# A change to a kernel

A Trainium2 kernel in raw Bass for eight cores. Each change is traced through the code before it is run; then its result is given, and at the end why.

## The inputs

From the reference program:

~~~python
kernel_name = 'mk_sandwich_d1_jaxref_2048_fb4429'
def setup_inputs(seed: int = 0):
    np.random.seed(seed)
    _w = jnp.asarray
    def _L0_attn_setup():
        import jax, jax.numpy as jnp
        import numpy as np
        DIM = 2048
        HEADS = 32
        WINDOW = 8
        B = 4
        N = 197
        def _local_mask(w, n):
            i = jnp.arange(n)[:, None]
            j = jnp.arange(n)[None, :]
            d = jnp.abs(i - j).astype(jnp.float32)
            in_win = (j >= i - w) & (j < i + w)
            return jnp.where(in_win, (w - d / 2.0) / w, 0.0)
        key = jax.random.key(seed)
        k1, k2, k3, k4 = jax.random.split(key, 4)
        x = jax.random.normal(k1, (B, N, DIM), dtype=jnp.float32)
        qkv_w = jax.random.normal(k2, (3 * DIM, DIM), dtype=jnp.float32) * 0.02
        proj_w = jax.random.normal(k3, (DIM, DIM), dtype=jnp.float32) * 0.02
        proj_b = jax.random.normal(k4, (DIM,), dtype=jnp.float32) * 0.02
        return {'x': x, 'qkv_w': qkv_w, 'proj_w': proj_w, 'proj_b': proj_b}
    _L0_attn_in = _L0_attn_setup()
    def _L0_ffn_setup():
        import jax, jax.numpy as jnp
        import numpy as np
        D_IN = 2048
        D_OUT = 2048
        EPS = 1e-05
        key = jax.random.key(seed)
        k_x, k_w = jax.random.split(key)
        x = jax.random.normal(k_x, (8, 2048, D_IN), dtype=jnp.float32)
        weight = jax.random.normal(k_w, (D_OUT, D_IN), dtype=jnp.float32)
        gamma = jnp.ones((D_OUT,), dtype=jnp.float32)
        beta = jnp.zeros((D_OUT,), dtype=jnp.float32)
        ln_weight = jnp.ones((D_IN,), dtype=jnp.float32)
        ln_bias = jnp.zeros((D_IN,), dtype=jnp.float32)
        return {'x': x, 'weight': weight, 'gamma': gamma, 'beta': beta, 'ln_weight': ln_weight, 'ln_bias': ln_bias}
    _L0_ffn_in = _L0_ffn_setup()
    _d = {
        "L0_attn_x": _L0_attn_in["x"],
        "L0_attn_qkv_w": _L0_attn_in["qkv_w"],
        "L0_attn_proj_w": _L0_attn_in["proj_w"],
        "L0_attn_proj_b": _L0_attn_in["proj_b"],
        "L0_ffn_weight": _L0_ffn_in["weight"],
        "L0_ffn_gamma": _L0_ffn_in["gamma"],
        "L0_ffn_beta": _L0_ffn_in["beta"],
        "L0_ffn_ln_weight": _L0_ffn_in["ln_weight"],
        "L0_ffn_ln_bias": _L0_ffn_in["ln_bias"],
    }
    _x0 = _d["L0_attn_x"]
    _d["L0_attn_x"] = jax.random.normal(jax.random.fold_in(jax.random.key(seed), 1), (1, 8192, 2048), dtype=_x0.dtype)
    del _x0
    return _d
~~~

## The kernel

This version passes the check below. Parts that the changes do not touch are left out, as marked.

~~~python
import numpy as np
import ml_dtypes
import concourse.bass as bass
import concourse.mybir as mybir
from concourse.bass_utils import run_bass_kernel_spmd
F32 = mybir.dt.float32
BF16 = mybir.dt.bfloat16
FP8 = mybir.dt.float8e4
U8 = mybir.dt.uint8
AF = mybir.ActivationFunctionType
ALU = mybir.AluOpType
AX = mybir.AxisListType
D = 2048
HD = 64
NCORES = 8
OWN = 1024
HALO = 8
NT = 8
TOK = OWN + 2 * HALO
# ... lines 20 to 22 left out
BAND = WRAP + 16
# ... lines 24 to 28 left out
NB = 512
HALFW = 8 * NB
FULLW = 16 * NB
VROW = 8 * 128
V_ITEMS = ([(0, vt) for vt in range(8)] + [(0, 8)] + [(1, vt) for vt in range(8)]
           + [(2, vt) for vt in range(8)] + [(2, 8)] + [(3, vt) for vt in range(8)])
STEPS = 64
ACT_APPLIES = (0, 5, 7)
LEAD = 1
FFN0 = 1 + NT - LEAD
# ... lines 39 to 44 stand in the diff
        self.sem = nc.alloc_semaphore(name)
        self.n = 0
    def on(self, inst):
        self.n += 1
        inst.then_inc(self.sem, 1)
        return self.n
def build_program():
    nc = bass.Bass("TRN2", target_bir_lowering=False)
    x_hbm = nc.dram_tensor("x_shard", [OWN + 2 * HALO, D], F32, kind="ExternalInput").ap()
    qk_strips = nc.dram_tensor("qk_strips", [32, 128, 16, 128], F32, kind="ExternalInput").ap()
    v_w = nc.dram_tensor("v_w", [4, 4, 128, 4 * NB], F32, kind="ExternalInput").ap()
    proj_wt = nc.dram_tensor("proj_wt", [4, 4, 128, 4 * NB], F32, kind="ExternalInput").ap()
# ... lines 57 to 65 left out
    def sem(name):
        return nc.alloc_semaphore(name)
    base = (nc.sbuf_base + 63) // 64 * 64
    at_small = base
    at_attn = at_small + 2624
# ... lines 71 to 74 left out
    at_f = at_v + 16 * VROW * 2
    size_f = 69760
    nc.alloc_sbuf_tensor("arena", [128, at_f + size_f - nc.sbuf_base], U8)
    def place(name, cols, dtype, at, rows=128):
        return nc.alloc_sbuf_tensor_at(name, [rows, cols], dtype, offset=at)
    ident = place("identb", 128, BF16, at_small)
    tst = place("tst", NT * 16, F32, at_small + 512)
    amaxc = place("amaxc", 32, F32, at_small + 1024)
    bnst = place("bnst", 9 * 24, F32, at_small + 1152)
    mv = place("mv", 9 * 4, F32, at_small + 2016)
    soft = place("soft", 48, F32, at_small + 2176)
    scalev = place("scalev", 1, F32, at_small + 2368)
    colmax = place("colmax", 1, F32, at_small + 2400)
    srow = place("srow", 1, F32, at_small + 2432, rows=1)
    epsv = place("epsv", 1, F32, at_small + 2464)
    eps2 = place("eps2", 1, F32, at_small + 2496)
# ... lines 91 to 98 stand in the diff
    xbuf4 = place("xbuf4", D, F32, at_f + 40960)
    xhalo = place("xhalo", D, F32, at_f + 51840, rows=2 * HALO)
    lnbf = place("lnbf", 2 * D, BF16, at_wp + 24576)
    lnT = place("lnT", 16 * TOK, BF16, at_lnT)
    VTOK = place("VTOK", 16 * VROW, BF16, at_v)
    Wf = place("Wf", 16 * VROW * 2, FP8, at_v)
    fwstage = place("fwstage", 2 * HS, F32, at_f)
    wbf = place("wbf", 4 * D, BF16, at_f + 8192)
# ... lines 107 to 109 left out
    VH = place("VH", D, BF16, at_f + 36352, rows=2 * HALO)
    wrapb = place("wrapb", NT * WRAP, BF16, at_f + 40448)
    KTz = place("KTz", 4 * TOK, BF16, at_f + 40960)
    vhal = place("vhal", NB, F32, at_f + 49280, rows=64)
# ... lines 114 to 120 left out
    junk = place("junk", D, BF16, at_f + 65536)
# ... lines 122 to 125 left out
    gam = place("gam", D, F32, at_wp)
    bet = place("bet", D, F32, at_wp + 8192)
# ... lines 128 to 130 left out
    xnT4 = attnT[:].rearrange("p (m c s) -> p m s c", c=128, s=4)
# ... lines 132 to 135 left out
    banks = [nc.alloc_psum_tensor(f"bank{i}", [128, NB], F32) for i in range(8)]
    vbanks = banks[0:4]
    tpx = [banks[4][:].bitcast(BF16), banks[5][:].bitcast(BF16)]
    qkbanks = banks[0:3]
    sbanks = banks[3:5]
    obanks = [banks[5], banks[6]]
    mbanks = [banks[7], banks[2], banks[0], banks[1], banks[3], banks[4], banks[5], banks[6]]
    ident_in_sem = sem("ident_in")
    consts = sem("consts")
    var_ready = sem("x_var_ready")
# ... lines 146 to 151 stand in the diff
    tx_v = sem("x_evacuated_v")
    tx_s = sem("x_evacuated_s")
    vq_in = [sem(f"v_w_quarter_in{i}") for i in range(4)]
    vw_in = [sem(f"v_w_in{ng}") for ng in range(1, 4)]
    tile_mm = sem("v_tile_mm")
    v_evv = sem("v_evacuated_v")
    v_evs = sem("v_evacuated_s")
    v_half = sem("v_halos_half_copied")
    d_clear = sem("d_cleared")
    vb_in = [sem(f"v_shifted_in{i}") for i in range(3)]
    def xs(u):
        slot = (u - 1) % 5
        if u == 0:
            return xhalo[:]
        return xbuf[:, slot * D:(slot + 1) * D] if slot < 3 else (xbuf3 if slot == 3 else xbuf4)[:]
    def x_rows(u):
        return 2 * HALO if u == 0 else 128
# ... lines 169 to 175 left out
    def x_evac(u, half):
        src = tpx[half].rearrange("p (k c) -> p k c", c=128)
        parts = [(0, 0, 8), (8, 8 + OWN, 8)] if u == 0 else [(0, 8 + 128 * (u - 1), 128)]
        return [(lnT3[:, half * 8:(half + 1) * 8, do:do + wd], src[:, :, so:so + wd]) for so, do, wd in parts]
    def v_evac(n):
        ng, vt = V_ITEMS[n]
# ... lines 182 to 199 left out
    centred = sem("centred")
# ... lines 201 to 241 left out
    def done_groups(G, half):
        return [n for n in range(5 * STEPS // 4) if step(G) and (16 * n + 15) // 10 == 2 * G + half]
# ... lines 244 to 246 left out
    def fw_strip(i):
        return ffn_wt[(i // 2) * 128:(i // 2 + 1) * 128, (i % 2) * HS:(i % 2 + 1) * HS]
    def fw_slot(i):
        return fwstage[:, (i % 2) * HS:(i % 2 + 1) * HS]
    def fw_sign(i):
        return Wf[:, (i // 2) * 2 * VROW + (i % 2) * HS:(i // 2) * 2 * VROW + (i % 2 + 1) * HS]
    lead = [("p", t_, ng) for t_, ng in ((0, 0), (0, 1), (1, 0), (1, 1), (2, 0), (2, 1), (0, 2), (1, 2), (2, 2), (0, 3))]
    rest = [("p", t_, ng) for t_ in range(LEAD, NT) for ng in range(4) if ("p", t_, ng) not in lead]
    ffn = [("f", t_, ng) for t_ in range(NT) for ng in range(4)]
    order = lead + rest + ffn
    gidx = {g: i for i, g in enumerate(order)}
    early = [(i, kc) for i in range(4) for kc in range(14)] + [(i, 14) for i in range(4)]
# ... lines 259 to 262 left out
    bank_mm = sem("t_bank_mm")
    evacd = sem("t_evacd")
# ... lines 265 to 283 left out
    y_in = [sem("t_y_in0"), sem("t_y_in1")]
    f_made = sem("t_f_made")
    last_made = sem("t_last_made")
    last_sq = sem("t_last_sq")
    last_y = sem("t_last_y")
    last_mean = sem("t_last_mean")
    last_centred = sem("t_last_centred")
    last_out = sem("t_last_out")
    f_sq = sem("t_f_sq")
    f_bias = sem("t_f_bias")
# ... lines 294 to 299 stand in the diff
    s_own = Count(nc, "s_own")
    def sc(t_, i, n=1):
        return tst[:, t_ * 16 + i:t_ * 16 + i + n]
    def at(t_):
        return abuf[:, (t_ % 3) * D:(t_ % 3 + 1) * D]
    def xb(t_):
        return xnb[:, (t_ % 2) * D:(t_ % 2 + 1) * D]
    def xt(t_):
# ... lines 308 to 312 left out
    def ft(t_):
        return fbuf[:, (t_ % 3) * D:(t_ % 3 + 1) * D]
    def yt(t_):
        return ybuf[:, (t_ % 2) * D:(t_ % 2 + 1) * D]
    def bank(i):
        return mbanks[i % NBANK][:]
    def block(ap, ng):
        return ap[:, ng * NB:(ng + 1) * NB]
# ... lines 321 to 323 left out
    def job(j):
        return 0 <= j < NT
    with nc.Block() as blk:
        @blk.sync
        def _(q):
            q.dma_start(out=xhalo[0:8, :], in_=x_hbm[0:8, :]).then_inc(x_in[0], 16)
            q.dma_start(out=xhalo[8:16, :], in_=x_hbm[OWN + HALO:OWN + 2 * HALO, :]).then_inc(x_in[0], 16)
# ... lines 331 to 341 left out
            def shift_v(ph):
                if ph >= 3:
                    q.wait_ge(o_mm, 2 * (ph - 2))
                done, to = vb_in[ph % 3], VB4[:, ph % 3]
                for a in range(4):
                    q.dma_start(out=to[32 * a + 16:32 * a + 32], in_=VTOK4[32 * a + 16:32 * a + 32, ph]).then_inc(done, 16)
                for a in range(3):
                    q.dma_start(out=to[32 * a:32 * a + 16], in_=VTOK4[32 * a + 32:32 * a + 48, ph]).then_inc(done, 16)
                q.dma_start(out=to[96:112, 0:7, :], in_=VTOK4[0:16, ph, 1:8, :]).then_inc(done, 16)
                q.dma_start(out=to[96:112, 7, :], in_=VH3[:, ph, :]).then_inc(done, 16)
# ... lines 352 to 364 left out
            def turn(j):
                q.wait_ge(xn_blk, j + 1)
                for a in range(2):
                    for b in range(4):
                        to, of = word_blocks(j, a, b)
                        q.dma_start(out=to, in_=of).then_inc(xn_low[j], 16)
            def load_y(t_):
                q.wait_ge(y_out, 16 * (t_ + 1))
                if t_ >= 2:
                    q.wait_ge(out_made, t_ - 1)
                q.dma_start(out=yt(t_), in_=y_hbm[128 * t_:128 * t_ + 128, :]).then_inc(y_in[t_ % 2], 16)
# ... lines 376 to 382 left out
            q.wait_ge(bank_mm, gidx[("p", NT - 1, 0)] + 1)
            q.dma_start(out=gam[:], in_=bias_bc[1]).then_inc(gb_in[0], 16)
            q.dma_start(out=bet[:], in_=bias_bc[2]).then_inc(gb_in[1], 16)
            turn(4)
            q.wait_ge(bank_mm, gidx[("p", NT - 1, 3)] + 1)
# ... lines 388 to 393 left out
            for t_ in range(3, NT):
                load_y(t_)
            for ng in range(4):
                q.wait_ge(out_made, NT + ng)
                q.dma_start(out=block(out_hbm[OWN - 128:OWN, :], ng), in_=block(ft(NT - 1), ng)).then_inc(last_out, 16)
            q.wait_ge(last_out, 64)
        @blk.gpsimd
        def _(g_):
# ... lines 402 to 408 stand in the diff
            def load_v(ng):
                g_.dma_start(out=vwbf[:, (ng % 2) * FULLW:(ng % 2 + 1) * FULLW].rearrange("p (q c) -> p q c", q=4),
                             in_=v_w[ng].rearrange("q p c -> p q c")).then_inc(vw_in[ng - 1], 16)
            def load_strip(n):
                if n >= 4:
                    g_.wait_ge(group_mm, 5 * (n // 2 - 1))
                g_.dma_start(out=wslot(n), in_=qk_strips[n // 2 + 16 * (n % 2)].rearrange("p k c -> p (k c)")
                             ).then_inc(qk_in[n % 4], 16)
            def load_proj(ng):
                g_.dma_start(out=Wp[:, ng * FULLW:(ng + 1) * FULLW].rearrange("p (q c) -> p q c", q=4),
                             in_=proj_wt[ng].rearrange("q p c -> p q c")).then_inc(wp_in[ng], 16)
            def wrap(H):
                g_.wait_ge(masked, H + 1)
                first = g_own.on(g_.tensor_add(ws4(H), ts4(H)[:, :, :, 0:WRAP], four(wrapb, H, WRAP)))
                g_.wait_ge(g_own.sem, first)
                g_.tensor_add(ws4(H)[:, :, :, 0:16], ws4(H)[:, :, :, 0:16], ts4(H)[:, :, :, WRAP:BAND]).then_inc(wrapped, 1)
# ... lines 425 to 437 left out
            g_.memset(Dm[:], 0.0).then_inc(d_clear, 1)
            g_.wait_ge(tile_mm, 9)
# ... lines 440 to 442 left out
            g_.wait_ge(tile_mm, 17)
# ... lines 444 to 448 left out
            g_.wait_ge(mask_in[1], 16)
            def centre(H):
                g_.wait_ge(maxed, H + 1)
                g_.tensor_add(ws3(H), ws3(H), each(neg_max(H))).then_inc(centred, 1)
            def norm(H):
                g_.wait_ge(recip, H + 1)
                if H >= 2:
                    g_.wait_ge(turned, H - 1)
                g_.tensor_mul(pns(H).rearrange("p (u c) -> p u c", c=WRAP), ws3(H), each(rtotal(H))).then_inc(normed, 1)
# ... lines 458 to 467 left out
            g_.wait_ge(group_mm, 75)
            g_.dma_start(out=lnw[:], in_=lnwb_bc[0]).then_inc(lnp_in[0], 16)
            g_.dma_start(out=lnb[:], in_=lnwb_bc[1]).then_inc(lnp_in[1], 16)
            wrap(PAIRS - 2)
            centre(PAIRS - 2)
            g_.wait_ge(group_mm, 5 * STEPS // 4)
# ... lines 474 to 477 left out
            g_.dma_start(out=xre[:], in_=x_hbm[HALO:HALO + 128, :]).then_inc(xre_in, 16)
            centre(PAIRS - 1)
            norm(PAIRS - 1)
            def xn_high_blocks(c):
                g_.wait_ge(xn_blk, c + 1)
                for a in range(2, 4):
                    for b in range(4):
                        to, of = word_blocks(c, a, b)
                        g_.dma_start(out=to, in_=of).then_inc(xn_high[c], 16)
            def store_y(j):
                g_.dma_start(out=y_hbm[128 * j:128 * j + 128, :], in_=at(j)).then_inc(y_out, 16)
            for s_ in range(1, SLOTS + 1):
                j, c = s_ - 1, s_ - 2
                if job(j - 1):
                    g_.wait_ge(xre_in, 16 * min(j + 1, NT))
                    if j >= 2:
                        g_.wait_ge(y_out, 16 * (j - 1))
                    store_y(j - 1)
                if s_ == 3:
                    g_.wait_ge(col_max, 1)
                    g_.tensor_reduce(srow[0:1, :], colmax[:], axis=AX.C, op=ALU.max).then_inc(all_max, 1)
                if job(c):
                    xn_high_blocks(c)
                if job(j):
                    g_.wait_ge(y_made, j + 1)
                    if j + 1 < NT:
                        g_.dma_start(out=xre[:], in_=x_hbm[HALO + 128 * (j + 1):HALO + 128 * (j + 2), :]
                                     ).then_inc(xre_in, 16)
                u = s_ - FFN0 - 1
                if 0 <= u < NT - 1:
                    g_.wait_ge(out_made, u + 1)
                    g_.dma_start(out=out_hbm[128 * u:128 * u + 128, :], in_=ft(u)).then_inc(out_done[u % 3], 16)
            for i in range(3):
                g_.wait_ge(out_done[i], 16 * len(range(i, NT - 1, 3)))
        @blk.tensor
        def _(t):
            def x_transposes(u):
                t.wait_ge(*x_applied(u))
                rows = x_rows(u)
                for half in range(2):
                    if u:
                        t.wait_ge(tx_v if half == 0 else tx_s, u)
                    for k8 in range(8):
                        kc = half * 8 + k8
                        last = t.transpose(tpx[half][:, k8 * 128:k8 * 128 + rows],
                                           ls(u)[0:rows, kc * 128:(kc + 1) * 128], ident[0:rows, 0:rows])
                    last.then_inc(half_tx, 1)
# ... lines 525 to 527 left out
            def v_part(n, i):
                v_tile(n, 4 * i, 4 * i + 4)
            def v_tile(n, k0, k1):
# ... lines 531 to 539 left out
                for kc in range(k0, k1):
                    last = t.matmul(vbanks[n % 4][:], lnT[:, kc * TOK + 128 * vt:kc * TOK + 128 * vt + 128],
                                    vwbf[:, (ng % 2) * FULLW + kc * NB:(ng % 2) * FULLW + (kc + 1) * NB],
                                    start=(kc == 0), stop=(kc == 15))
                if k1 == 16:
                    last.then_inc(tile_mm, 1)
            def v_halos(n):
# ... lines 547 to 551 left out
                for k8 in range(8):
                    for q in range(4):
                        kc = q // 2 * 8 + k8
                        last = t.matmul(vbanks[n % 4][32 * q:32 * q + 2 * HALO, :],
                                        lnT[:, kc * TOK + OWN:kc * TOK + OWN + 2 * HALO],
                                        vwbf[:, (q % 2) * FULLW + kc * NB:(q % 2) * FULLW + (kc + 1) * NB],
                                        start=(k8 == 0), stop=(k8 == 7))
                last.then_inc(tile_mm, 1)
            def qk(n0, n1):
                for n in range(n0, n1):
                    gg, kc = divmod(n, 16)
                    ph, gi = divmod(gg, 5)
                    is_k, c0, wd = groups[gi]
                    if kc == 0:
# ... lines 566 to 575 left out
                    last = t.matmul(qkbanks[gg % 3][:, 0:wd],
                                    wslot(2 * ph + is_k)[:, kc * 128:(kc + 1) * 128],
                                    lnT[:, kc * TOK + c0:kc * TOK + c0 + wd],
                                    start=(kc == 0), stop=(kc == 15))
                    if kc == 15:
                        last.then_inc(group_mm, 1)
            def scores_ready(H):
# ... lines 583 to 587 left out
                elif H == 0:
                    t.wait_ge(*v_evacuated(31))
            def scores(H):
                ph, b0 = H // 2, 4 * (H % 2)
                for i in range(4):
                    for a in range(4):
                        c0 = 128 * (b0 + i) + 32 * a
                        last = t.matmul(sbanks[H % 2][32 * a:32 * a + 32, 2 * BAND * i:2 * BAND * (i + 1)],
                                        qt(ph)[:, c0:c0 + 32], ktz(ph)[:, :, c0:c0 + BAND], start=True, stop=True)
                last.then_inc(score_mm, 1)
# ... lines 598 to 604 left out
            def values(H):
# ... lines 606 to 608 left out
                for i in range(4):
                    b = 4 * (H % 2) + i
                    for half, rows in ((0, VTOK4[:, ph, b, :]), (1, VB4[:, ph % 3, b, :])):
                        for h in range(2):
                            last = t.matmul(out[64 * h:64 * h + 64, i, :, 16 * half:16 * half + 16],
                                            rows[:, 64 * h:64 * h + 64],
                                            probs[:, :, 2 * i + h, 16 * half:16 * half + 16], start=True, stop=True)
                last.then_inc(o_mm, 1)
            def tail_mm(i, k0, k1):
                stage, t_, ng = order[i]
                for kc in range(k0, k1):
                    if i < 5 and kc in (0, 14, 15):
                        t.wait_ge(o_ev, 2 * max(kc + 1, 14))
                    if kc == 0:
                        if stage == "p" and t_ < 3:
                            t.wait_ge(wp_in[ng], 16)
                        if i >= NBANK:
                            t.wait_ge(evacd, i - NBANK + 1)
                        elif i == 1 or i == 3:
                            t.wait_ge(k_ev, 45 + k_through[i + 1])
                        elif i == 2:
                            t.wait_ge(q_ev, 32)
                        elif i == 7:
                            t.wait_ge(o_ev, PAIRS)
                        elif i == 4 or i == 5:
                            t.wait_ge(masked, PAIRS + i - 5)
                        elif i == 6:
                            t.wait_ge(o_ev, PAIRS - 1)
                    rhs = (Wp[:, (ng * 16 + kc) * NB:(ng * 16 + kc + 1) * NB] if stage == "p"
                           else Wf[:, kc * 2 * VROW + ng * NB:kc * 2 * VROW + (ng + 1) * NB])
                    lhs = attnT4[:, t_, kc, :] if stage == "p" else xnT4[:, 4 * t_ + kc // 4, kc % 4, :]
                    last = t.matmul(bank(i), lhs, rhs,
# ... lines 641 to 651 stand in the diff
            v_part(1, 1)
            v_part(2, 0)
            v_part(2, 1)
            x_transposes(4)
            v_part(0, 2)
            v_part(1, 2)
            v_part(2, 2)
            v_part(3, 0)
            v_part(3, 1)
            x_transposes(5)
            v_part(3, 2)
            v_part(0, 3)
            v_part(1, 3)
            v_part(2, 3)
            x_transposes(6)
            v_part(3, 3)
            v_tile(4, 0, 16)
            v_part(5, 0)
            v_part(5, 1)
            x_transposes(7)
            v_part(5, 2)
            v_part(5, 3)
            v_part(6, 0)
            x_transposes(8)
            v_part(6, 1)
            v_part(6, 2)
            v_part(7, 0)
            v_part(6, 3)
            v_part(7, 1)
            v_part(7, 2)
            v_part(7, 3)
# ... lines 683 to 710 left out
            def fill(n0, n1):
                for i, kc in early[n0:n1]:
                    tail_mm(i, kc, kc + 1)
# ... lines 714 to 729 left out
                tail_mm(i, 15, 16)
            for i in range(5, len(lead)):
                tail_mm(i, 0, 16)
            for s_ in range(1, SLOTS):
                stage, t_ = ("p", s_ - 1 + LEAD) if s_ < FFN0 else ("f", s_ - FFN0)
                if s_ == FFN0:
                    t.wait_ge(signed, 32)
                if stage == "f":
# ... lines 738 to 744 stand in the diff
            def x_copy(u):
                s.wait_ge(half_tx, 2 * u + 2)
                for dst, src in x_evac(u, 1):
                    last = s.copy(dst, src)
                last.then_inc(tx_s, 1)
            def v_copy(n):
                s.wait_ge(tile_mm, n + 1)
                if V_ITEMS[n][1] == 8:
                    if n > 8:
                        s.wait_ge(*v_evacuated(8))
                    for i in range(2):
                        s.copy(vhal[32 * i:32 * i + 2 * HALO, :],
                               vbanks[n % 4][64 + 32 * i:64 + 32 * i + 2 * HALO, :]).then_inc(v_half, 1)
# ... lines 758 to 760 left out
            def qk_copy(gg):
                ph, gi = divmod(gg, 5)
                is_k, c0, wd = groups[gi]
# ... lines 764 to 766 left out
                if is_k:
                    s.copy(ktz(ph)[0:64, 0, c0:c0 + wd], qkbanks[gg % 3][0:64, 0:wd])
                    s.copy(ktz(ph)[64:128, 1, c0:c0 + wd], qkbanks[gg % 3][64:128, 0:wd]).then_inc(k_ev, 1)
                else:
                    s.copy(qt(ph)[:, c0 - 8:c0 - 8 + wd], qkbanks[gg % 3][:, 0:wd]).then_inc(q_ev, 1)
# ... lines 772 to 776 left out
            def rstd(dst, src, n, ready, eps, scale=1.0):
                s.wait_ge(ready, n)
                s.wait_ge(s_own.sem, s_own.on(s.activation(dst, src, AF.Ln, bias=eps[:], scale=scale)))
# ... lines 780 to 782 left out
            def x_apply(u):
                rows = x_rows(u)
                s.wait_ge(var_ready, u + 1)
                s.wait_ge(s_own.sem, s_own.on(s.activation(mvc(u, 2)[0:rows], mvc(u, 1)[0:rows], AF.Ln,
                                                          bias=epsv[0:rows, :])))
                s.wait_ge(s_own.sem, s_own.on(s.activation(mvc(u, 2)[0:rows], mvc(u, 2)[0:rows], AF.Exp, scale=-0.5)))
                s.wait_ge(s_own.sem, s_own.on(s.activation(mvc(u, 3)[0:rows], mvc(u, 0)[0:rows], AF.Identity,
                                                          scale=mvc(u, 2)[0:rows])))
                if u >= 2:
                    s.wait_ge(half_tx, 2 * (u - 2) + 2)
                s.activation(ls(u)[0:rows, :], xs(u), AF.Identity, scale=mvc(u, 2)[0:rows],
                             bias=mvc(u, 3)[0:rows]).then_inc(applied_s, 1)
            s.wait_ge(consts, 3)
            s.activation(warm[:], warm[:], AF.Exp)
# ... lines 797 to 804 stand in the diff
            x_rstd(4)
            x_copy(4)
            x_apply(5)
            x_copy(5)
            x_rstd(6)
            v_copy(1)
            x_copy(6)
            v_copy(3)
            x_apply(7)
            x_rstd(8)
            x_copy(7)
            v_copy(5)
            x_copy(8)
# ... lines 818 to 822 left out
            def expo(H):
                s.wait_ge(centred, H + 1)
# ... lines 825 to 850 left out
            for n, strips in lead_strips.items():
                s.wait_ge(evacd, n + 1)
                for i in strips:
                    sign(i)
            for s_ in range(1, SLOTS + 1):
                todo = list(tail_strips(s_))
                j, u = s_ - 1, s_ - FFN0 - 1
                if job(j):
                    s.wait_ge(evacd, gidx[("p", j, 3)] + 1)
                    if j:
                        s.wait_ge(y_sq, j)
                    s.activation(junk[:], at(j), AF.Square, accum_out=sc(j, 4)).then_inc(a_sq, 1)
                if s_ == FFN0:
                    s.wait_ge(max_in, 16)
                    s.wait_ge(gb_in[0], 16)
                    s.activation(gam[:], gam[:], AF.Identity, scale=scalev[:]).then_inc(gam_scaled, 1)
                if 0 <= u < NT - 1:
                    s.wait_ge(f_made, u + 1)
                    if job(j):
                        s.wait_ge(a_sq, j + 1)
                    elif j == NT:
# ... lines 872 to 874 left out
                    s.activation(junk[:], ft(u), AF.Square, accum_out=sc(u, 14)).then_inc(f_sq, 1)
                if job(j):
# ... lines 877 to 879 left out
                if 0 <= u < NT - 1:
                    rstd(sc(u, 14), sc(u, 14), u + 1, f_var, epsv).then_inc(f_rstd, 1)
                    s.wait_ge(f_bias, u + 1)
                    s.activation(ft(u), ft(u), AF.Identity, bias=sc(u, 15), scale=sc(u, 14)).then_inc(f_normed, 1)
                if u == NT - 2:
                    s.wait_ge(f_sq, NT - 1)
                    for ng in range(4):
                        if ng == 3:
# ... lines 888 to 904 stand in the diff
                    s.wait_ge(y_made, j + 1)
                    s.wait_ge(a_sq, j + 1)
                    if job(u):
                        s.wait_ge(f_sq, u + 1)
                    s.activation(junk[:], at(j), AF.Square, accum_out=sc(j, 10)).then_inc(y_sq, 1)
                    rstd(sc(j, 12), sc(j, 12), j + 1, y_var, eps2, 1.0 + EPS).then_inc(y_rstd, 1)
        @blk.vector
        def _(v):
            def then(inst):
# ... lines 914 to 921 stand in the diff
                if u not in ACT_APPLIES:
                    v.bn_aggr(mvc(u, 0, 2)[0:rows], bnst[0:rows, 24 * u:24 * u + 24]).then_inc(var_ready, 1)
                    return
                then(v.bn_aggr(mvc(u, 0, 2)[0:rows], bnst[0:rows, 24 * u:24 * u + 24]))
                v.tensor_scalar(mvc(u, 0)[0:rows], mvc(u, 0)[0:rows], -1.0, None, ALU.mult).then_inc(var_ready, 1)
            def x_apply(u):
                if u >= 2:
                    v.wait_ge(half_tx, 2 * (u - 2) + 2)
                v.wait_ge(rstd_ready, len([i for i in range(u + 1) if i not in ACT_APPLIES]))
                v.tensor_scalar(ls(u), xs(u), mvc(u, 0), mvc(u, 2), ALU.subtract, ALU.mult).then_inc(applied_v, 1)
            def x_copy(u):
                v.wait_ge(half_tx, 2 * u + 1)
                for dst, src in x_evac(u, 0):
                    last = v.tensor_copy(dst, src)
                last.then_inc(tx_v, 1)
            def v_copy(n):
                ng, vt = V_ITEMS[n]
                v.wait_ge(tile_mm, n + 1)
                if vt == 8:
                    for i in range(2):
                        v.wait_ge(v_half, 2 * (n // 16) + i + 1)
                        rows = slice(32 * i, 32 * i + 2 * HALO)
                        last = v.tensor_add(VH[:, (ng + i) * NB:(ng + i + 1) * NB], vbanks[n % 4][rows, :], vhal[rows, :])
                    last.then_inc(v_evv, 1)
# ... lines 946 to 953 left out
                             four(maskm, H, BAND)).then_inc(masked, 1)
            def amax(i):
                v.wait_ge(fw_in[i % 2], 16 * (i // 2 + 1))
                v.reduce_max(amaxc[:, i:i + 1], fw_slot(i), axis=AX.X,
                             apply_absolute_value=True).then_inc(amaxed, 1)
            v.memset(epsv[:], EPS).then_inc(consts, 1)
            v.memset(eps2[:], EPS * EPS).then_inc(consts, 1)
            v.memset(warm[:], 0.0).then_inc(consts, 1)
# ... lines 962 to 972 stand in the diff
            x_copy(3)
            x_apply(4)
            x_stats(5)
            x_copy(4)
            x_stats(6)
            x_copy(5)
            x_apply(6)
# ... lines 980 to 982 left out
            x_copy(6)
            x_stats(8)
            v_copy(4)
            x_copy(7)
            x_apply(8)
            x_copy(8)
# ... lines 989 to 995 left out
            def top(H):
                v.wait_ge(wrapped, H + 1)
                v.reduce_max(neg_max(H), ws3(H), axis=AX.X, negate=True).then_inc(maxed, 1)
            def sums(H):
                v.wait_ge(exped, H + 1)
                then(v.reduce_sum(total(H), ws3(H), axis=AX.X))
                v.reciprocal(rtotal(H), total(H)).then_inc(recip, 1)
            def turn(H):
# ... lines 1004 to 1006 left out
                for a in range(4):
                    rows = slice(32 * a, 32 * a + 32)
                    last = v.transpose(dm(H)[rows, 256 * a:256 * a + 256], pns(H)[rows, :])
                last.then_inc(turned, 1)
# ... lines 1011 to 1031 left out
            def evac(t_, ng):
                i = gidx[("p", t_, ng)]
                v.wait_ge(bank_mm, i + 1)
                v.scalar_tensor_tensor(at(t_)[:, ng * NB:(ng + 1) * NB], bank(i), 1.0,
                                       projb[:, ng * NB:(ng + 1) * NB], ALU.mult, ALU.add,
                                       accum_out=sc(t_, ng)).then_inc(evacd, 1)
            def evac_ffn(t_, ng):
                i = gidx[("f", t_, ng)]
                if ng == 0 and t_ >= 3:
                    v.wait_ge(out_done[t_ % 3], 16 * (t_ // 3))
                v.wait_ge(bank_mm, i + 1)
                v.tensor_mul(ft(t_)[:, ng * NB:(ng + 1) * NB], bank(i),
                             gam[:, ng * NB:(ng + 1) * NB]).then_inc(evacd, 1)
            def stats_of(total_, squares, mean, var, sq_sem, n, var_sem):
                then(v.tensor_scalar(mean, total_, 1.0 / D, None, ALU.mult))
                then(v.tensor_mul(total_, mean, mean))
                v.wait_ge(sq_sem, n)
                v.tensor_scalar(var, squares, 1.0 / D, total_, ALU.mult, ALU.subtract).then_inc(var_sem, 1)
            v.wait_ge(projb_in, 16)
            for n, (stage, t_, ng) in enumerate(lead):
                evac(t_, ng)
                for i in lead_strips.get(n, ()):
                    amax(i)
            v.wait_ge(lnp_in[0], 16)
            v.wait_ge(lnp_in[1], 16)
            for s_ in range(1, SLOTS + 1):
                j, c, u, p = s_ - 1, s_ - 2, s_ - FFN0, s_ - FFN0 - 1
                def take(ng):
                    if s_ < FFN0:
                        if ng == 0 and s_ >= 3:
# ... lines 1062 to 1073 stand in the diff
                if job(c):
                    v.wait_ge(y_sq, c + 1)
                    then(v.scalar_tensor_tensor(ymid[:], at(c), sc(c, 11), lnw[:], ALU.subtract, ALU.mult))
                    v.wait_ge(y_rstd, c + 1)
                    v.scalar_tensor_tensor(xb(c), ymid[:], sc(c, 12), lnb[:], ALU.mult, ALU.add).then_inc(xn_made, 1)
                    if c == 0:
                        v.wait_ge(signed, 32)
                        v.wait_ge(amaxed, 32)
# ... lines 1082 to 1085 left out
                    v.transpose(xt(c).bitcast(F32).rearrange("p (k q s) -> p k s q", q=32, s=2),
                                xb(c).bitcast(F32).rearrange("p (k s q) -> p k s q", s=2, q=32)).then_inc(xn_blk, 1)
                if s_ == FFN0:
                    v.wait_ge(gam_scaled, 1)
                    v.wait_ge(gb_in[1], 16)
                if job(j):
                    v.wait_ge(evacd, gidx[("p", j, 3)] + 1)
                    then(v.reduce_sum(sc(j, 9), sc(j, 0, 4), axis=AX.X))
# ... lines 1094 to 1103 stand in the diff
                    v.wait_ge(v_own.sem, square)
                    then(v.tensor_scalar(fin[:, 10:11], fin[:, 14:15], 1.0 / D, EPS, ALU.mult, ALU.add))
                    v.scalar_tensor_tensor(fin[:, 12:13], fin[:, 9:10], -1.0 / (D * D), fin[:, 10:11],
# ... lines 1107 to 1121 stand in the diff
                if job(p):
                    v.wait_ge(f_made, p + 1)
                    stats_of(sc(p, 13), sc(p, 14), sc(p, 15), sc(p, 14), f_sq, p + 1, f_var)
                if job(j):
                    v.wait_ge(a_rstd, j + 1)
                    v.tensor_mul(sc(j, 8), sc(j, 5), sc(j, 7))
                    v.wait_ge(xre_in, 16 * (j + 1))
                    v.wait_ge(a_sq, j + 1)
                    v.scalar_tensor_tensor(at(j), at(j), sc(j, 7), xre[:], ALU.mult, ALU.add,
# ... lines 1131 to 1152 stand in the diff
                if 0 <= u < NT - 1:
# ... lines 1154 to 1160 stand in the diff
def column_blocks(w):
    return np.ascontiguousarray(w.T.reshape(4, 4, 128, 4, NB).transpose(3, 0, 2, 1, 4).reshape(4, 4, 128, 4 * NB))
def _host_prep(L0_attn_x, L0_attn_qkv_w, L0_attn_proj_w, L0_attn_proj_b,
               L0_ffn_weight, L0_ffn_gamma, L0_ffn_beta, L0_ffn_ln_weight,
               L0_ffn_ln_bias):
    bf = ml_dtypes.bfloat16
    x = np.ascontiguousarray(np.asarray(L0_attn_x, dtype=np.float32)[0])
    qkv_w = np.asarray(L0_attn_qkv_w, dtype=np.float32)
# ... lines 1169 to 1185 left out
    xp = np.zeros((SEQ + 2 * HALO, D), np.float32)
    xp[HALO:HALO + SEQ] = x
    x_shards = [np.ascontiguousarray(xp[c * OWN: c * OWN + OWN + 2 * HALO])
# ... lines 1189 to 1217 left out
def kernel(**inputs):
# ... lines 1219 to 1223 left out
    out = np.concatenate([np.asarray(res.results[c]["out"]) for c in range(NCORES)], axis=0)
    return out.reshape(1, SEQ, D).astype(np.float32)
~~~

## The check

Each version is built for the chip and then run in the instruction-level simulator with its race detector on. The run must end, and the outputs must be finite and agree with the reference within bounds. A version can fail by a data race, a semaphore race, a deadlock, NaN or inf, wrong values, a read of memory that it has not written, or a refusal by the build. The simulator fills memory that was never written with NaN and refuses most reads of bytes that still belong to an earlier tile. The race detector takes semaphore waits and drains, with what follows from them, as order. Queue order serves between TensorE's matmuls and transposes, except in the row-tile case below; on another engine it does not order a compute instruction's write after an earlier compute instruction's read, whatever the distance. It also counts as data races, when nothing orders them, two engines on one PSUM bank and 32-partition quadrant, reads included; two matmuls from different row tiles of one tiling mode into one bank and quadrant; and two Pool instructions in which different Q7 cores both read or both write the same 16 partitions, the cores being counted from each operand's start partition. A wait on an engine's compute instruction covers its earlier compute instructions. Most reads of SBUF or PSUM bytes last written under another tensor's name are refused, padding included.

## Change 1, to the kernel above

~~~diff
--- before.py
+++ after.py
@@ -39,6 +39,7 @@
 SLOTS = FFN0 + NT
 NBANK = 8
 HS = 1024
+HALFB = NB // 2
 ATT_STRIPS = 27
 class Count:
     def __init__(self, nc, name):
@@ -91,8 +92,8 @@
     attnT = place("attnT", 16 * OWN, BF16, at_attn)
     vwbf = place("vwbf", 2 * FULLW, BF16, at_attn)
     projb = place("projb", D, F32, at_lnp)
-    warm = place("warm", 1, F32, at_small + 2592)
-    fin = place("fin", 16, F32, at_small + 2528)
+    warm = place("warm", 1, F32, at_small + 2608)
+    fin = place("fin", 20, F32, at_small + 2528)
     Wp = place("Wp", 4 * FULLW, BF16, at_wp)
     xbuf = place("xbuf", 3 * D, F32, at_wp)
     xbuf3 = place("xbuf3", D, F32, at_f)
@@ -146,6 +147,7 @@
     padded = sem("padded")
     x_in = [sem(f"x_in{u}") for u in range(9)]
     rstd_ready = sem("x_rstd_ready")
+    x_half_in = {u: sem(f"x_first_half_in{u}") for u in (1, NT)}
     applied_v = sem("x_applied_v")
     applied_s = sem("x_applied_s")
     half_tx = sem("x_half_transposed")
@@ -294,6 +296,7 @@
     f_normed = sem("t_f_normed")
     out_made = sem("t_out_made")
     gam_scaled = sem("t_gam_scaled")
+    last_half = sem("t_last_bank_half_mm")
     out_done = [sem(f"t_out_done{i}") for i in range(3)]
     v_own = Count(nc, "v_own")
     g_own = Count(nc, "g_own")
@@ -402,7 +405,12 @@
             def load_x(u):
                 if u >= 6:
                     g_.wait_ge(*x_applied(u - 5))
-                g_.dma_start(out=xs(u), in_=x_hbm[HALO + 128 * (u - 1):HALO + 128 * u, :]).then_inc(x_in[u], 16)
+                rows = x_hbm[HALO + 128 * (u - 1):HALO + 128 * u, :]
+                if u in x_half_in:
+                    g_.dma_start(out=xs(u)[:, 0:HS], in_=rows[:, 0:HS]).then_inc(x_half_in[u], 16)
+                    g_.dma_start(out=xs(u)[:, HS:D], in_=rows[:, HS:D]).then_inc(x_in[u], 16)
+                else:
+                    g_.dma_start(out=xs(u), in_=rows).then_inc(x_in[u], 16)
             def load_quarter(i):
                 c0 = i * 4 * NB
                 g_.dma_start(out=vwbf[:, c0:c0 + 4 * NB], in_=v_w[0, i]).then_inc(vq_in[i], 16)
@@ -641,11 +649,20 @@
                                     start=(kc == 0), stop=(kc == 15))
                 if k1 == 16:
                     last.then_inc(bank_mm, 1)
+            def last_group():
+                i, t_ = len(order) - 1, NT - 1
+                t.wait_ge(evacd, i - NBANK + 1)
+                for half, done in ((0, last_half), (1, bank_mm)):
+                    for kc in range(16):
+                        c0 = kc * 2 * VROW + 3 * NB + HALFB * half
+                        last = t.matmul(bank(i)[:, HALFB * half:HALFB * (half + 1)], xnT4[:, 4 * t_ + kc // 4, kc % 4, :],
+                                        Wf[:, c0:c0 + HALFB], start=(kc == 0), stop=(kc == 15))
+                    last.then_inc(done, 1)
             t.wait_ge(ident_in_sem, 16)
             x_transposes(0)
             x_transposes(1)
+            v_part(0, 0)
             x_transposes(2)
-            v_part(0, 0)
             x_transposes(3)
             v_part(1, 0)
             v_part(0, 1)
@@ -738,7 +755,9 @@
                     t.wait_ge(xn_low[t_], 128)
                     t.wait_ge(xn_high[t_], 128)
                 for ng in range(4):
-                    if gidx[(stage, t_, ng)] >= len(lead):
+                    if s_ == SLOTS - 1 and ng == 3:
+                        last_group()
+                    elif gidx[(stage, t_, ng)] >= len(lead):
                         tail_mm(gidx[(stage, t_, ng)], 0, 16)
         @blk.scalar
         def _(s):
@@ -797,8 +816,8 @@
             x_apply(0)
             x_copy(0)
             x_rstd(1)
+            x_copy(1)
             x_rstd(2)
-            x_copy(1)
             x_rstd(3)
             x_copy(2)
             x_copy(3)
@@ -888,17 +907,23 @@
                             s.wait_ge(y_in[(NT - 1) % 2], 16 * ((NT - 1) // 2 + 1))
                             s.activation(yt(NT - 1), yt(NT - 1), AF.Identity, bias=sc(NT - 1, 8), scale=-1.0
                                          ).then_inc(last_y, 1)
-                        s.wait_ge(last_made, ng + 1)
-                        s.activation(block(junk, ng), block(ft(NT - 1), ng), AF.Square,
-                                     accum_out=fin[:, 4 + ng:5 + ng]).then_inc(last_sq, 1)
+                        if ng < 3:
+                            s.wait_ge(last_made, ng + 1)
+                            s.activation(block(junk, ng), block(ft(NT - 1), ng), AF.Square,
+                                         accum_out=fin[:, ng:ng + 1]).then_inc(last_sq, 1)
+                    for half, to in ((0, 3), (1, 7)):
+                        cols = slice(3 * NB + HALFB * half, 3 * NB + HALFB * (half + 1))
+                        s.wait_ge(last_made, 4 + half)
+                        s.activation(junk[:, cols], ft(NT - 1)[:, cols], AF.Square,
+                                     accum_out=fin[:, to:to + 1]).then_inc(last_sq, 1)
                 if u == NT - 1:
-                    s.wait_ge(last_sq, 4)
+                    s.wait_ge(last_sq, 5)
                     s.wait_ge(f_var, NT)
                     s.wait_ge(s_own.sem, s_own.on(s.activation(fin[:, 11:12], fin[:, 7:8], AF.Ln, bias=fin[:, 12:13],
                                                               scale=1.0 / D)))
                     s.activation(fin[:, 11:12], fin[:, 11:12], AF.Exp, scale=-0.5).then_inc(f_rstd, 1)
                     s.wait_ge(last_mean, 1)
-                    for ng in (2, 3):
+                    for ng in (1, 2, 3):
                         s.activation(block(ft(u), ng), block(ft(u), ng), AF.Identity,
                                      bias=fin[:, 13:14]).then_inc(last_centred, 1)
                 if job(j):
@@ -914,8 +939,13 @@
                 v.wait_ge(v_own.sem, v_own.on(inst))
             def x_stats(u):
                 rows = x_rows(u)
-                v.wait_ge(x_in[u], 32 if u == 0 else 16)
+                if u in x_half_in:
+                    v.wait_ge(x_half_in[u], 16)
+                else:
+                    v.wait_ge(x_in[u], 32 if u == 0 else 16)
                 for c in range(4):
+                    if u in x_half_in and c == 2:
+                        v.wait_ge(x_in[u], 16)
                     done = v_own.on(v.bn_stats(bnst[0:rows, 24 * u + 6 * c:24 * u + 6 * c + 6],
                                                xs(u)[:, c * NB:(c + 1) * NB]))
                 v.wait_ge(v_own.sem, done)
@@ -962,11 +992,11 @@
             x_stats(0)
             x_stats(1)
             x_copy(0)
+            x_apply(1)
             x_stats(2)
-            x_apply(1)
+            x_copy(1)
             x_apply(2)
             x_stats(3)
-            x_copy(1)
             x_apply(3)
             x_copy(2)
             x_stats(4)
@@ -1062,12 +1092,20 @@
                             v.wait_ge(y_out, 16 * (s_ - 2))
                         if ("p", s_, ng) not in lead:
                             evac(s_, ng)
-                    elif s_ < SLOTS:
+                    elif s_ < SLOTS and not (u == NT - 1 and ng == 3):
                         evac_ffn(u, ng)
-                    if u == NT - 1:
+                    if u == NT - 1 and ng < 3:
                         v.wait_ge(evacd, gidx[("f", u, ng)] + 1)
                         v.scalar_tensor_tensor(block(ft(u), ng), block(ft(u), ng), 1.0, block(bet, ng), ALU.mult, ALU.add,
-                                               accum_out=fin[:, ng:ng + 1]).then_inc(last_made, 1)
+                                               accum_out=fin[:, 15 + ng:16 + ng]).then_inc(last_made, 1)
+                    elif u == NT - 1:
+                        for half, (done, n) in enumerate(((last_half, 1), (bank_mm, len(order)))):
+                            c0 = HALFB * half
+                            cols = slice(3 * NB + c0, 3 * NB + c0 + HALFB)
+                            v.wait_ge(done, n)
+                            then(v.tensor_mul(ft(u)[:, cols], bank(len(order) - 1)[:, c0:c0 + HALFB], gam[:, cols]))
+                            v.scalar_tensor_tensor(ft(u)[:, cols], ft(u)[:, cols], 1.0, bet[:, cols], ALU.mult, ALU.add,
+                                                   accum_out=fin[:, 18 + half:19 + half]).then_inc(last_made, 1)
                 if s_ == 2:
                     v.wait_ge(amaxed, 32)
                     v.reduce_max(colmax[:], amaxc[:, 0:32], axis=AX.X).then_inc(col_max, 1)
@@ -1094,10 +1132,10 @@
                     stats_of(sc(j, 9), sc(j, 4), sc(j, 5), sc(j, 6), a_sq, j + 1, a_var)
                 take(0)
                 if p == NT - 1:
-                    v.wait_ge(last_made, 4)
-                    summed = v_own.on(v.reduce_sum(fin[:, 8:9], fin[:, 0:4], axis=AX.X))
-                    v.wait_ge(last_sq, 3)
-                    part = v_own.on(v.reduce_sum(fin[:, 14:15], fin[:, 4:7], axis=AX.X))
+                    v.wait_ge(last_made, 5)
+                    summed = v_own.on(v.reduce_sum(fin[:, 8:9], fin[:, 15:20], axis=AX.X))
+                    v.wait_ge(last_sq, 4)
+                    part = v_own.on(v.reduce_sum(fin[:, 14:15], fin[:, 0:4], axis=AX.X))
                     v.wait_ge(v_own.sem, summed)
                     square = v_own.on(v.tensor_mul(fin[:, 9:10], fin[:, 8:9], fin[:, 8:9]))
                     v.wait_ge(v_own.sem, part)
@@ -1107,15 +1145,13 @@
                                            ALU.mult, ALU.add).then_inc(f_var, 1)
                     v.tensor_scalar(fin[:, 13:14], fin[:, 8:9], -1.0 / D, None, ALU.mult).then_inc(last_mean, 1)
                     v.wait_ge(last_mean, 1)
-                    v.wait_ge(last_sq, 4)
-                    for ng in (0, 1):
-                        centred = v_own.on(v.tensor_scalar(block(ft(p), ng), block(ft(p), ng), fin[:, 13:14], None, ALU.add))
-                    v.wait_ge(v_own.sem, centred)
+                    v.wait_ge(last_sq, 5)
+                    then(v.tensor_scalar(block(ft(p), 0), block(ft(p), 0), fin[:, 13:14], None, ALU.add))
                     v.wait_ge(f_rstd, NT)
                     v.wait_ge(last_y, 1)
                     for ng in range(4):
-                        if ng >= 2:
-                            v.wait_ge(last_centred, ng - 1)
+                        if ng:
+                            v.wait_ge(last_centred, ng)
                         v.scalar_tensor_tensor(block(ft(p), ng), block(ft(p), ng), fin[:, 11:12], block(yt(p), ng),
                                                ALU.mult, ALU.subtract).then_inc(out_made, 1)
                     continue
@@ -1131,22 +1167,28 @@
                                            accum_out=sc(j, 9)).then_inc(y_made, 1)
                 for i in tail_strips(s_):
                     amax(i)
-                take(1)
-                if job(p):
+                def bias():
                     v.wait_ge(f_rstd, p + 1)
                     then(v.tensor_mul(sc(p, 15), sc(p, 15), sc(p, 14)))
                     v.tensor_scalar(sc(p, 15), sc(p, 15), sc(p, 8), -1.0, ALU.add, ALU.mult).then_inc(f_bias, 1)
+                def residual():
+                    v.wait_ge(y_in[p % 2], 16 * (p // 2 + 1))
+                    v.wait_ge(f_normed, p + 1)
+                    v.tensor_add(ft(p), ft(p), yt(p)).then_inc(out_made, 1)
+                if u == NT - 1:
+                    bias()
+                take(1)
+                if u == NT - 1:
+                    residual()
+                if job(p) and u < NT - 1:
+                    bias()
                 take(2)
                 if job(j):
                     if s_ < FFN0 - 1:
                         take(3)
                     v.wait_ge(y_made, j + 1)
                     stats_of(sc(j, 9), sc(j, 10), sc(j, 11), sc(j, 12), y_sq, j + 1, y_var)
-                def residual():
-                    v.wait_ge(y_in[p % 2], 16 * (p // 2 + 1))
-                    v.wait_ge(f_normed, p + 1)
-                    v.tensor_add(ft(p), ft(p), yt(p)).then_inc(out_made, 1)
-                if job(p) and u == NT - 1:
+                if job(p) and NT - 3 <= u < NT - 1:
                     residual()
                 if not (job(j) and s_ < FFN0 - 1):
                     take(3)
@@ -1154,7 +1196,7 @@
                     v.wait_ge(evacd, gidx[("f", u, 3)] + 1)
                     v.scalar_tensor_tensor(ft(u), ft(u), 1.0, bet[:], ALU.mult, ALU.add,
                                            accum_out=sc(u, 13)).then_inc(f_made, 1)
-                if job(p) and u < NT - 1:
+                if job(p) and u < NT - 3:
                     residual()
     return nc
 _NC_CACHE = {}
~~~

### Trace

1. The diff, hunk by hunk.
   - `HALFB = NB // 2` is 256.
   - `fin` grows from 16 to 20 columns; `warm` moves to `at_small + 2608`.
   - New semaphores: `x_half_in` for u = 1 and 8, and `last_half`.
   - `load_x` splits tiles 1 and 8 into two DMAs of 1024 columns.
   - `last_group` computes the final FFN block as two 256-column halves of one bank; `v_part(0, 0)` moves before `x_transposes(2)`; the tail loop calls `last_group` for `s_ == SLOTS - 1`, `ng == 3`.
   - ScalarE: `x_copy(1)` moves before `x_rstd(2)`; last-tile squares go to `fin` 0..2, 3 and 7; `last_sq` reaches 5; centring covers blocks 1..3.
   - VectorE: `x_stats` waits per half; `x_apply(1)` and `x_copy(1)` move; `take` has a half-bank path; sums use `fin` 15..19; centring covers block 0 only; `bias` and `residual` are reordered.

2. Space for `fin`. It holds 20 * 4 = 80 bytes from 2528, ending at 2608. `warm` takes 2608 to 2612, and `at_attn` starts at 2624. Nothing overlaps there.

3. Split loads. Is each half awaited before it is read? For u = 1, columns 0..1023 raise `x_half_in[1]` to 16 and columns 1024..2047 raise `x_in[1]` to 16. `x_stats` reads chunks c = 0, 1 after the first, and at `c == 2` it executes `v.wait_ge(x_in[u], 16)`. For u = 8 the slot is 7 % 5 = 2, inside `xbuf`, and `load_x` still waits on `x_applied(3)`. Each semaphore serves a single DMA, so a partial count cannot be filled by another. `x_apply(1)` and `x_apply(8)` follow both waits on VectorE.

4. Opening order. Could the earlier `v_part(0, 0)` block the transposes that its operands need? Tile 0 spans token columns 0..127, which come from u = 0 and u = 1. VectorE runs stats 0, stats 1, copy 0, apply 1, stats 2, copy 1, apply 2. ScalarE runs copy 0, rstd 1, copy 1, rstd 2. Apply 1 needs one `rstd_ready`, from rstd 1. Copies 1 need `half_tx` 3 and 4, which transposes 1 supply, and none of these needs transposes 2. Apply 2 follows copy 1 and needs `half_tx` 2. The waits inside `v_tile` are left out; on the printed lines no cycle appears.

5. Final-slot constants. `FFN0` = 1 + 8 - 1 = 8 and `SLOTS` = 16. `order` has 32 + 32 = 64 groups. At `s_` = 15, VectorE has u = 7 and p = 6, while ScalarE's own u is 6 = NT - 2. At `s_` = 16, p = 7.

6. Counts for the last tile. `last_made` rises by 1 for each of blocks 0, 1, 2 and for each half, giving 5; ScalarE waits for 1, 2, 3, then 4 and 5. Squares land in `fin` 0, 1, 2, 3, 7. VectorE waits `last_sq` for 4 and reduces `fin[:, 0:4]`, exactly the first four; column 7 goes to `Ln`, whose bias, column 12, carries the other squares and the mean. The sums occupy 15, 16, 17, 18, 19 and are reduced by `fin[:, 15:20]` after `last_made` 5. Column 14 remains separate. The arithmetic agrees.

7. `evacd` and `bank_mm`. The final block no longer calls `evac_ffn`, so `evacd` ends at 63. Does a wait need 64? The `gidx[("f", u, 3)] + 1` wait is guarded to u < 7, and `last_group` asks for 63 - 8 + 1 = 56. `bank_mm` rises once, after half 1, to 64, and VectorE waits for `len(order)` = 64.

8. Bias and residual at u = 7. `bias()` waits `f_rstd` 7, supplied by ScalarE in slot 15 after `f_var`, which `stats_of` has already raised. ScalarE then waits `f_bias` 7 and raises `f_normed` 7; `residual()` follows `take(1)`. No later VectorE instruction is needed for that chain. For u = 5 and 6, `residual` follows `bias`, so `f_normed` 5 and 6 can arrive. `out_made` becomes 7 before the last four increments, matching the sync queue's waits from 8 to 11.

9. Centring. ScalarE raises `last_centred` for blocks 1, 2, 3, and VectorE waits `last_centred` with ng. Block 0 is closed by `then(...)`. ScalarE's in-place writes come after `f_var` 8, `last_sq` 5 and `last_mean` 1.

10. The half-bank group. i = 63, so `bank(63)` is `mbanks[7]`, that is `banks[6]`. Half 0 writes columns 0..255 over all 128 partitions with 16 matmuls, then `last.then_inc(done, 1)` raises `last_half` to 1. Half 1 at once issues 16 matmuls into columns 256..511 of that bank. Does its `start=True` destroy half 0? As the Trainium skill's PSUM page states, `first_mm` clears bits and not data, and half 0 accumulates no more, so the values survive.

11. Who else touches `banks[6]` then? VectorE, for half = 0, executes `v.wait_ge(done, n)` with `last_half` 1, then `v.tensor_mul(ft(u)[:, cols], bank(len(order) - 1)[:, c0:c0 + HALFB], gam[:, cols])`, which reads columns 0..255 of `banks[6]`. Is half 1 held until that read ends? In `last_group` the only wait is `t.wait_ge(evacd, i - NBANK + 1)`, before both halves; between them there is none. Nor does VectorE wait for `bank_mm` 64 before half 0's read: that wait comes in the second trip of its loop. So the read and half 1's writes are unordered.

12. Do the disjoint columns help? The PSUM page says a collision is by bank and 32-partition quadrant, also at disjoint columns of the bank, and a TensorE write against a VectorE read is one such pair. Both accesses span all four quadrants of `banks[6]`. The check counts that as a data race.

13. Weighing. The split loads, new order, counters and `fin` columns close. The certain fault is the unordered pair on `banks[6]`: half 1's matmuls against VectorE's read of half 0, present on every schedule since no semaphore path joins them. The values would come out right in arithmetic, and no deadlock precedes it. The forecast is a data race reported for a PSUM bank conflict.

Verdict before the run: it fails with a data race (chance of passing: 4 in 100).

### Result

The version was refused by the build.

~~~text
AssertionError: SBUF tensor warm_57 offset=19120 not aligned to 32
  line 1263, in kernel: _NC_CACHE["nc"] = build_program()
  line 95, in build_program: warm = place("warm", 1, F32, at_small + 2608)
  line 80, in place: return nc.alloc_sbuf_tensor_at(name, [rows, cols], dtype, offset=at)
~~~

## Trying a fix

The build refuses `warm` because offset 19120 is not a multiple of 32. From `at_small + 2608`, `at_small` is 16512, itself a multiple of 32, but 2608 = 81 * 32 + 16. The change set this off by moving `warm` directly behind the 80-byte `fin`; trace step 2 checked overlap, not alignment. The next aligned offset, 2624, is `at_attn`. A repair needs an aligned place. Restoring 2592 avoids moving the larger areas: it shares bytes only with `fin` column 16. `warm` is used once before ScalarE's first rstd, and that column is first written for the last tile. No other printed placement was moved by the change. The build stopped before simulation, so the PSUM conflict of steps 11 and 12 remains. It needs separate banks or a wait between halves; a second bank keeps the intended overlap.

~~~diff
--- before.py
+++ after.py
@@ -93,5 +93,5 @@
     vwbf = place("vwbf", 2 * FULLW, BF16, at_attn)
     projb = place("projb", D, F32, at_lnp)
-    warm = place("warm", 1, F32, at_small + 2608)
+    warm = place("warm", 1, F32, at_small + 2592)
     fin = place("fin", 20, F32, at_small + 2528)
     Wp = place("Wp", 4 * FULLW, BF16, at_wp)
@@ -652,9 +652,9 @@
             def last_group():
                 i, t_ = len(order) - 1, NT - 1
-                t.wait_ge(evacd, i - NBANK + 1)
                 for half, done in ((0, last_half), (1, bank_mm)):
+                    t.wait_ge(evacd, i - NBANK + 1 + half)
                     for kc in range(16):
                         c0 = kc * 2 * VROW + 3 * NB + HALFB * half
-                        last = t.matmul(bank(i)[:, HALFB * half:HALFB * (half + 1)], xnT4[:, 4 * t_ + kc // 4, kc % 4, :],
+                        last = t.matmul(bank(i + half)[:, HALFB * half:HALFB * (half + 1)], xnT4[:, 4 * t_ + kc // 4, kc % 4, :],
                                         Wf[:, c0:c0 + HALFB], start=(kc == 0), stop=(kc == 15))
                     last.then_inc(done, 1)
@@ -1104,5 +1104,5 @@
                             cols = slice(3 * NB + c0, 3 * NB + c0 + HALFB)
                             v.wait_ge(done, n)
-                            then(v.tensor_mul(ft(u)[:, cols], bank(len(order) - 1)[:, c0:c0 + HALFB], gam[:, cols]))
+                            then(v.tensor_mul(ft(u)[:, cols], bank(len(order) - 1 + half)[:, c0:c0 + HALFB], gam[:, cols]))
                             v.scalar_tensor_tensor(ft(u)[:, cols], ft(u)[:, cols], 1.0, bet[:, cols], ALU.mult, ALU.add,
                                                    accum_out=fin[:, 18 + half:19 + half]).then_inc(last_made, 1)
~~~

Offset 2592 is aligned. VectorE's `rstd_ready` waits put ScalarE's use of `warm` before the later `fin` write. Half 0 stays in `banks[6]`; half 1 uses `mbanks[0]`, `banks[7]`, after `evacd` 57, raised for group 56 in slot 14. That count does not depend on the final group, so no cycle arises. Remaining risks are an unexpected rule on the shared `warm` bytes and left-out waits in the reordered opening. Chance of passing: 85 in 100.

The patched version passed the check.

The run confirms that the patched version builds and meets the check; it was not run on a chip. The patch cures the fault for the check, and its second bank removes the pair of steps 11 and 12. No run tested either hunk alone. `warm` gives up bytes of its own and shares `fin` column 16; the line that raises `rstd_ready`, on which the text before the run rests their order, is left out. Printed lines give that order too: VectorE's `v.wait_ge(y_sq, c + 1)` comes before the last tile, and ScalarE raises `y_sq` after its use of `warm`. The half-bank overlap is kept.

## Why change 1 failed

The deciding rule comes from the message: a tensor placed with `alloc_sbuf_tensor_at` as `place` calls it here starts on a multiple of 32. The Trainium skill's SBUF page asks only that an operand start at a multiple of its element size, which an `F32` tensor at 2608 would meet; the allocator is stricter. Before the change `fin` ended at 2592, so the next free byte was also an aligned one.

On a chip. The build refuses this version, so no program exists and nothing reaches a chip.

The trace in hindsight. Step 2 stopped short. Its sentence "Nothing overlaps there" is true, but it tested only overlap and the end at 2624, and took any free byte for a legal start. The printed `place` lines give a hint: one-column `F32` tensors of 4 bytes stand 32 bytes apart at 2368, 2400, 2432, 2464 and 2496, and the other small offsets before the change, such as 2016 and 2176, divide by 32.

Step 13 then said that the `fin` columns close and forecast a data race, although a refused build is met before any race.

Steps 10 to 12 hold against the code and the PSUM page, but the refused version never reached the simulator, so no run reported that race. The patched version removes the pair: half 1 goes to another bank. Step 13's remark that the values would come out right holds for the arithmetic only: by that page, colliding reads on a chip mostly return wrong data.

To carry over. When a change moves a tensor placed at a hand-written SBUF offset, divide the new offset by 32 as well as checking that its bytes are free. Do this before ranking any race, since a refused build comes first.
